# Placement of the down-projection weight's magnitude sums within the first batch's hand-ordered schedule

A Trainium2 kernel in Tile, reviewed for correctness before it was run.

## The reference

~~~python
import numpy as np
import jax
import jax.numpy as jnp
def _softmax(x, axis=-1):
    return jax.nn.softmax(x, axis=axis)
def _gelu(x):
    return jax.nn.gelu(x, approximate=True)
def _silu(x):
    return jax.nn.silu(x)
def _sigmoid(x):
    return jax.nn.sigmoid(x)
def _layernorm(x, axis=-1, eps=1e-05):
    m = jnp.mean(x, axis=axis, keepdims=True)
    v = jnp.var(x, axis=axis, keepdims=True)
    return (x - m) / jnp.sqrt(v + eps)
def _scatter_add(tgt, idx, src, axis=0):
    return tgt.at[idx].add(src)
def _segment_sum(src, seg, n):
    return jax.ops.segment_sum(src, seg, n)
kernel_name = 'mk_cond_seq_d1_seqx_r2_8b4419'
def setup_inputs(seed: int=0):
    np.random.seed(seed)
    _w = jnp.asarray
    def _rec_inputs():
        import jax
        import jax.numpy as jnp
        _rk = jax.random.key(seed)
        x = -0.0003929 + 0.9999 * jax.random.normal(jax.random.fold_in(_rk, 1), (4, 1024, 512), jnp.float32)
        _lenS = 1024 - jax.random.randint(jax.random.fold_in(_rk, 7), (4,), 0, max(1, 1024 // 4) + 1, jnp.int32)
        _lenS2 = 1024 - jax.random.randint(jax.random.fold_in(_rk, 8), (4,), 0, max(1, 1024 // 4) + 1, jnp.int32)
        cond_256 = -0.0209273 + 1.04763 * jax.random.normal(jax.random.fold_in(_rk, 11), (4, 128), jnp.float32)
        return (x, cond_256)
    x, cond_256 = _rec_inputs()
    def _L0_cond_setup():
        import jax, jax.numpy as jnp
        import numpy as np
        EPS = 1e-06
        def act_quant(x):
            scale = 127.0 / jnp.clip(jnp.max(jnp.abs(x), axis=-1, keepdims=True), 1e-05, None)
            return jnp.clip(jnp.round(x * scale), -128.0, 127.0) / scale
        def weight_quant(w):
            scale = 1.0 / jnp.clip(jnp.mean(jnp.abs(w)), 1e-05, None)
            return jnp.clip(jnp.round(w * scale), -1.0, 1.0) / scale
        key = jax.random.key(seed)
        k0, k1, k2, k3, k4 = jax.random.split(key, 5)
        B, S, D, FF, C = (4, 2048, 512, 2048, 128)
        return {'x': jax.random.normal(k0, (B, S, D), jnp.float32), 'cond': jax.random.normal(k1, (B, C), jnp.float32), 'norm_w': jax.random.normal(k2, (D, C), jnp.float32) * 0.02, 'up_w': jax.random.normal(k3, (2 * FF, D), jnp.float32) * 0.02, 'down_w': jax.random.normal(k4, (D, FF), jnp.float32) * 0.02}
    _L0_cond_all = _L0_cond_setup()
    _L0_cond_in = {k: v for k, v in _L0_cond_all.items() if k in ('norm_w', 'up_w', 'down_w')}
    del _L0_cond_all
    return {'x': x, 'cond_256': cond_256, 'L0_cond_norm_w': _L0_cond_in['norm_w'], 'L0_cond_up_w': _L0_cond_in['up_w'], 'L0_cond_down_w': _L0_cond_in['down_w']}
def reference(x, cond_256, L0_cond_norm_w, L0_cond_up_w, L0_cond_down_w):
    import jax
    import jax.numpy as jnp
    def _L0_cond_ref(x, cond, norm_w, up_w, down_w):
        import jax, jax.numpy as jnp
        import numpy as np
        EPS = 1e-06
        def act_quant(x):
            scale = 127.0 / jnp.clip(jnp.max(jnp.abs(x), axis=-1, keepdims=True), 1e-05, None)
            return jnp.clip(jnp.round(x * scale), -128.0, 127.0) / scale
        def weight_quant(w):
            scale = 1.0 / jnp.clip(jnp.mean(jnp.abs(w)), 1e-05, None)
            return jnp.clip(jnp.round(w * scale), -1.0, 1.0) / scale
        scale = cond @ norm_w.T + 1.0
        ms = jnp.mean(x * x, axis=-1, keepdims=True)
        h = x * (scale[:, None, :] * jax.lax.rsqrt(ms + EPS))
        u = h @ up_w.T
        val, gate = jnp.split(u, 2, axis=-1)
        h = val * jax.nn.gelu(gate, approximate=False)
        hq = h + jax.lax.stop_gradient(act_quant(h) - h)
        wq = down_w + jax.lax.stop_gradient(weight_quant(down_w) - down_w)
        y = hq @ wq.T
        return y + x
    x = _L0_cond_ref(x, cond_256, L0_cond_norm_w, L0_cond_up_w, L0_cond_down_w)
    return x
_drawn_inputs = setup_inputs
def setup_inputs(seed=0):
    import zlib
    import numpy as np
    out = dict(_drawn_inputs(seed))
    spreads = {}
    factors = {}
    for name, (base, spread) in spreads.items():
        noise = np.random.default_rng([zlib.crc32(name.encode()), seed]).standard_normal(out[name].shape)
        drawn = base * np.exp(spread * noise) if base else spread * noise
        out[name] = jnp.asarray(drawn.astype(out[name].dtype))
    for name, factor in factors.items():
        out[name] = (out[name] * factor).astype(out[name].dtype)
    return out
~~~

## The kernel before

This version passed the check below.

Parts that the change does not touch are left out, as marked.

~~~python
from contextlib import ExitStack
from itertools import islice, zip_longest
import concourse.bass as bass
import concourse.tile as tile
from concourse import bass_isa, mybir
from concourse.masks import make_identity
from concourse._compat import with_exitstack
F32 = mybir.dt.float32
F16 = mybir.dt.float16
BF16 = mybir.dt.bfloat16
F8 = mybir.dt.float8e4
I32 = mybir.dt.int32
AF = mybir.ActivationFunctionType
ALU = mybir.AluOpType
AX = mybir.AxisListType
PSUM = bass.MemoryType.PSUM
P = 128
EXPONENT = 0x7F800000
MAGIC = 1.5 * 2.0**23
EPS = 1e-6
W_UP = 2.0**12
X_UP = 2.0**8
C_ALL = 7
PLACE = {4: 0, 5: 1, 6: 2, 2: 3, 3: 4, 0: 5, 1: 6}
Y_FROM, Y_TO = 3, 5
W_AT = {
# ... lines 27 to 39 left out
):
    nc = tc.nc
    PE, ACT, DVE, POOL, SP = nc.tensor, nc.scalar, nc.vector, nc.gpsimd, nc.sync
    B, S, D = x.shape
    C = cond.shape[1]
    FF = down_w.shape[1]
    TOK = 512
    HALF = D // 2
    NA = TOK // P
    NK = D // P
    NJ = FF // P
# ... lines 51 to 53 left out
    cpool = ctx.enter_context(tc.tile_pool(name="const", bufs=1))
    sm = ctx.enter_context(tc.tile_pool(name="small", bufs=2))
    wpool = ctx.enter_context(tc.tile_pool(name="work", bufs=2))
    psum = ctx.enter_context(tc.tile_pool(name="psum", bufs=2, space=PSUM))
    ident = cpool.tile([P, P], F32, name="ident")
    neghalf = cpool.tile([P, 4], F32, name="neghalf")
    DVE.memset(neghalf, -0.5)
    emask = cpool.tile([P, 2], I32, name="emask")
    DVE.memset(emask, EXPONENT)
    undo = cpool.tile([P, 4], F32, name="undo")
# ... lines 64 to 66 left out
    unmagic = cpool.tile([P, 1], F32, name="unmagic")
    DVE.memset(unmagic, -MAGIC)
    one = cpool.tile([P, 1], F32, name="one")
    DVE.memset(one, 1.0)
    ones = one.to_broadcast([P, P])
    R = cpool.tile([P, 2, NA * 2048], F32, name="R")
    M_AT = NA * C_ALL * HALF
    NSLOT = NJ + 2
    H = cpool.tile([P, NSLOT, 2, TOK], F32, name="H")
    wd = cpool.tile([P, 2, 4, NJ // 2, P], BF16, name="wd")
    wd8 = wd.bitcast(F8).rearrange("p c k j (o y) -> p c k j o y", y=2)
    SXY = cpool.tile([P, 2, 7, 2, HALF], F16, name="SXY")
# ... lines 79 to 100 left out
    XP = R[:, 0, 0:4096].bitcast(F16)
    XP = XP.rearrange("p (l k t) -> p l k t", l=2, k=NK)
# ... lines 103 to 106 left out
    FAST = NJ - 2
# ... lines 108 to 120 left out
    def bank(tag, bufs, shape=None, name=None):
        return psum.tile(shape or [P, TOK], F32, name=name or tag, tag=tag, bufs=bufs)
    def po_bank(name, shape=None):
        return bank("po", 3, shape, name)
    scT = cpool.tile([P, NK, B], F32, name="scT")
    dx = cpool.tile([P, B], F32, name="dx")
    ux = cpool.tile([P, B], F32, name="ux")
# ... lines 128 to 160 left out
    def cond_largest(b0, b1):
# ... lines 162 to 164 left out
        mx = sm.tile([P, B], F32, name=f"mx_{b0}", tag="mx")[:, : b1 - b0]
# ... lines 166 to 173 left out
    def cond_range_steps(pm, b0, b1):
        n = b1 - b0
        dg = sm.tile([B, B], F32, name=f"dg_{b0}", tag="dg")[:n, :n]
        yield dg
        d4 = sm.tile([B, 1], F32, name=f"d4_{b0}", tag="d4")[:n]
# ... lines 179 to 200 left out
    def cond_rows():
        pr = po_bank("pr", [NK * B, P])
        PE.transpose(pr, scT.rearrange("p k b -> p (k b)"), ident)
        rows = sm.tile([NK * B, P], F32, name="rows", bufs=1)
        DVE.tensor_copy(rows, pr)
        SP.dma_start(out=rows_dram, in_=rows)
    def cond_load_scale(b):
        sc = wpool.tile([P, D], F32, name=f"sc_{b}", tag="sc", bufs=1)
# ... lines 209 to 215 left out
    sw = cpool.tile([P, NJ, 2], F32, name="sw")
    sg0 = sm.tile([P, NJ, 2], F32, name="sg_0", tag="sg")
    up_v = up_w.rearrange("(t j p) d -> j p t d", t=2, p=P)
    W_SLOT = {1: 12, 2: 13, 0: 14}
    W_EARLY = {3: 11, 4: 6, 5: 7, 6: 9, 7: 10, 8: 11}
    ROW_SLOT = {2: 16, 3: 8, 4: 15, 5: 16}
# ... lines 222 to 232 left out
    BY_SUM = 3
    def row_place(j):
        return H[:, ROW_SLOT.get(j, 15 + j % 2)]
    def w_largest(j, t0=0, t1=2):
        t = slice(t0, t1)
        am = sm.tile([P, 2], F32, name=f"wam_{j}_{t0}", tag="wam")[:, t]
# ... lines 239 to 245 left out
    def w_factor_steps(j, am, t0=0, t1=2):
# ... lines 247 to 253 left out
        if j not in iv:
            iv[j] = sm.tile([P, 2], F32, name=f"iv_{j}", tag="iv", bufs=3)
# ... lines 256 to 269 left out
    ROWS = 2
    LATE = 6
# ... lines 272 to 326 left out
    def s_parts(j):
        if j >= FAST:
            if j not in s_rows:
                s_rows[j] = [
                    wpool.tile([P, 2, 2, HALF], F16, name=f"s_rows_{j}_{n}", tag="xr") for n in range(2)
# ... lines 332 to 380 left out
    wmean = cpool.tile([P, 1], F32, name="wmean")
    wsc = cpool.tile([P, 1], F32, name="wsc")
    wsum = cpool.tile([P, 2 * NK], F32, name="wsum")
    HF = FF // 2
    ND = 2 * NK
# ... lines 386 to 392 left out
    def d_sum(n):
        jk = wpool.tile([P, HF], BF16, name=f"djk_{n}", tag="gm", bufs=1)
        ACT.activation(jk, d_part(n), AF.Abs, accum_out=wsum[:, n : n + 1])
    def d_total():
        part = sm.tile([P, 1], F32, name="wpart", bufs=1)
# ... lines 398 to 406 left out
    def d_fetch(n):
        if n == 2:
            v = H[:, NJ].rearrange("p h t -> p (h t)")
        else:
            tag = ("xn", "xt", None, "nx", "xn", "xt", "nx", "xn")[n]
            v = wpool.tile([P, HF], F32, name=f"dn_{n}", tag=tag, bufs=1)
# ... lines 413 to 417 left out
    def d_sign(n):
        y = n % 2
        if y == 0:
            tn[n // 2] = wpool.tile([P, HF], BF16, name=f"tn_{n}", tag="xr")
# ... lines 422 to 428 left out
    D_SUMS = [("T1", "B12", "B11"), ("T2", "B22", "T1"), ("T3", "B22", "B12"), ("T4", "B21", "T2")]
# ... lines 430 to 436 left out
    class Tokens:
        def __init__(self, b, a, at=None, nx_at=None):
            self.b, self.a = b, a
            if at is None:
                if b == 1 and a % 2:
                    v = wpool.tile([P, 2 * TOK], F32, name=f"xa_{b}_{a}", tag="am", bufs=1)
                    self.xn = v.rearrange("p (h d) -> p h d", h=2)
                else:
                    self.xn = wpool.tile([P, 2, D], F32, name=f"xn_{b}_{a}", tag="xn", bufs=1)
                self.xt = wpool.tile([P, 4, HALF], F32, name=f"xt_{b}_{a}", tag="xt", bufs=1)
# ... lines 447 to 453 left out
        def norm(self):
            b, a = self.b, self.a
            jk = self.xt.rearrange("p (h n) d -> p h (n d)", h=2)
            ssq = sm.tile([P, 2], F32, name=f"ssq_{b}_{a}", tag="ssq")
            self.rs = sm.tile([P, 2], F32, name=f"rs_{b}_{a}", tag="rs")
# ... lines 459 to 489 left out
        def high(self):
            if self.nx_at is None:
                self.nx = wpool.tile(
# ... lines 493 to 509 left out
    TERMS = [(w, 1 - w, k) for w in (1, 0) for k in range(2)] + [(0, 0, k) for k in range(2)]
    FIRST = {0: (0, 0), 1: (2, 0), 2: (2, 1)}
# ... lines 512 to 542 left out
    TMP = [H[:, 5], H[:, 14], H[:, 4], H[:, 12], H[:, 8]]
# ... lines 544 to 553 left out
    def gains(b):
        sg[b] = sm.tile([P, NJ, 2], F32, name=f"sg_{b}", tag="sg")
# ... lines 556 to 562 left out
    WHOLE = 6
    def plain_half(j, h, between=nothing):
# ... lines 565 to 568 left out
        t1 = wpool.tile([P, TOK], F32, name=f"g_{j}_{h}", tag="t1")
# ... lines 570 to 574 left out
    def plain_first(between):
# ... lines 576 to 590 left out
        t1 = wpool.tile([P, TOK], F32, name="g_0_0", tag="t1")
# ... lines 592 to 596 left out
    ):
        up = g < B * NJ
        prev = live.pop(g - 1, None)
        def first_value():
            product(5, g, cur["A"], False, True)
            cur["t2"] = wpool.tile([P, TOK], F32, name=f"t2_{g}", tag="t2")
            ACT.copy(cur["t2"], cur["A"])
        if up:
# ... lines 605 to 612 left out
            cur["v"] = wpool.tile([P, TOK], F32, name=f"v_{g}", tag="v")
# ... lines 614 to 617 left out
            cur["t1"] = wpool.tile([P, TOK], F32, name=f"t1_{g}", tag="t1")
# ... lines 619 to 645 left out
    def pair_max(b, i, h):
# ... lines 647 to 651 left out
        def largest():
            gm.append(wpool.tile([P, TOK], F32, name=f"gm_{b}_{i}_{h}", tag="gm", bufs=1))
            DVE.tensor_reduce(gm[0], v, AX.X, ALU.max, apply_absolute_value=True)
        return [largest, lambda: DVE.tensor_tensor(m, m, gm[0], ALU.max)]
    ready = sm.tile([P, 1], F32, name="ready", bufs=1)
# ... lines 657 to 659 left out
    def am_tile(b):
        return wpool.tile([P, 2 * TOK], F32, name=f"am_{b}", tag="am", bufs=1)
# ... lines 662 to 674 left out
    FOLD = 16
    def token_row(h, am):
        few = sm.tile([P, TOK // FOLD], F32, name=f"few_{h}", tag="few")[:FOLD]
# ... lines 678 to 680 left out
    def token_fold(h, few):
        row = wpool.tile([P, TOK], F32, name=f"row_{h}", tag="gm", bufs=1)[0:1]
# ... lines 683 to 721 left out
    def down_load(b, h, a):
        xr = wpool.tile([P, D], F32, name=f"xr_{b}_{h}_{a}", tag="xr")
# ... lines 724 to 797 left out
            xr = self.xrs[h][:, c]
            DVE.scalar_tensor_tensor(xr, v, self.dq[:, n : n + 1], xr, ALU.mult, ALU.add)
    ctx.enter_context(tc.manual_schedule())
    start_t = sm.tile([P, 1], F32, name="start_t", bufs=1)
    eps = sm.tile([P, 1], F32, name="eps", bufs=1)
    DVE.memset(eps, EPS)
    ACT.dma_start(out=cn, in_=cond)
    SP.dma_start(out=nw, in_=norm_w.rearrange("(k p) c -> p k c", p=P))
    ACT.activation(start_t, one, AF.Sqrt)
    X0 = H[:, 4:8].rearrange("p s h d -> p (s h) d")
    def first_load(n, m=1):
        SP.dma_start(
            out=X0[:, n : n + m],
            in_=xf[n * P : (n + m) * P, :].rearrange("(s p) d -> p s d", p=P),
        )
    ssq0 = sm.tile([P, 8], F32, name="ssq0", bufs=1)
    rs0 = sm.tile([P, 8], F32, name="rs0", bufs=1)
    def first_sum(n, eng=ACT):
        v, j, a = X0[:, n], junk[:, n % 4], ssq0[:, n : n + 1]
        if eng is ACT:
            ACT.activation(j, v, AF.Square, accum_out=a)
        else:
            eng.scalar_tensor_tensor(j, v, 1.0, v, ALU.mult, ALU.mult, accum_out=a)
    def rsqrt_root(n, m):
        z = sm.tile([P, m], F32, name=f"newton_{n}", bufs=1)
        ACT.activation(z, ssq0[:, n : n + m], AF.Sqrt, scale=1.0 / D, bias=eps)
        return z
    def rsqrt_steps(n, m, z):
        t, y = ssq0[:, n : n + m], rs0[:, n : n + m]
        ms = sm.tile([P, m], F32, name=f"mean_sq_{n}", bufs=1)
        DVE.reciprocal(y, z)
        yield
        DVE.tensor_scalar(ms, t, 1.0 / D, EPS, ALU.mult, ALU.add)
        yield
        DVE.tensor_tensor(z, y, y, ALU.mult)
        yield
        DVE.scalar_tensor_tensor(z, z, -0.5, ms, ALU.mult, ALU.mult)
        yield
        DVE.scalar_tensor_tensor(y, z, 1.5, y, ALU.add, ALU.mult)
    def first_scale(n, eng):
        r = rs0[:, n : n + 1]
        if eng is ACT:
            ACT.activation(X0[:, n], X0[:, n], AF.Copy, scale=r)
        else:
            eng.tensor_scalar(X0[:, n], X0[:, n], r, 1.0, ALU.mult, ALU.mult)
    def first_turn(n, pts):
        for k in range(NK):
            c = (n % NA) * P
            PE.transpose(pts[k][:, c : c + P], X0[:, n, k * P : (k + 1) * P], ident)
    def first_high(h, k, pt):
        c = slice(h * TOK, (h + 1) * TOK)
        ACT.activation(XP[:, 0, k, c], pt, AF.Copy, scale=scT[:, k, 0:1])
    def first_low(h, k, pt, eng=DVE):
        c = slice(h * TOK, (h + 1) * TOK)
        eng.scalar_tensor_tensor(
            XP[:, 1, k, c], pt, scT[:, k, 0:1], XP[:, 0, k, c], ALU.mult, ALU.subtract
        )
    def keep_warm(n):
        pz = bank("A", 2, name="pz")
        for i in range(n):
            PE.matmul(pz, warm[:, :P], warm, start=True, stop=True)
    first_load(0, 2)
    first_load(2, 2)
    w_load(0)
    first_load(4, 2)
    first_load(6, 2)
    w_load(1)
    w_load(2)
    keep_warm(3)
    pc = cond_first_row()
    cond_turn()
    keep_warm(5)
    cond_scale(0, pc)
    mx = cond_largest(0, 1)
    pm = cond_over(mx, 0, 1, "A")
    first_sum(0)
    first_sum(1, DVE)
    root = rsqrt_root(0, 2)
    cond_scale_rest()
    keep_warm(4)
    steps = cond_range_steps(pm, 0, 1)
    dg = next(steps)
    next(steps)
    next(steps)
    in_turn(rsqrt_steps(0, 2, root), steps)
    pd = cond_spread(dg, 0, 1, "A")
    keep_warm(7)
    first_sum(2)
    first_sum(3, DVE)
    am = w_largest(0, 1, 2)
    root = rsqrt_root(2, 2)
    factor = w_factor_steps(0, am, 1, 2)
    in_turn(rsqrt_steps(2, 2, root), islice(factor, 2))
    first_scale(0, ACT)
    first_scale(1, ACT)
    in_turn(factor)
    first_scale(3, DVE)
    first_scale(2, ACT)
    w_scale(0, (1,))
    cond_undo(pd, 0, 1)
    ptx = [po_bank(f"ptx_0_{k}") for k in range(3)] + [bank("A", 2, name="ptx_0_3")]
    for n in (0, 1, 3, 2):
        first_turn(n, ptx)
    w_turn(0, [bank("E", 2, name=f"pw_0_{t}") for t in (1, 0)], (1,))
    w_range(0, 0, 1)
    first_high(0, 0, ptx[0])
    w_high(0, (1,))
    w_scale(0, (0,))
    first_sum(4, DVE)
    w_low(0, (1,))
    w_gain(0)
    first_high(0, 1, ptx[1])
    first_high(0, 2, ptx[2])
    first_high(0, 3, ptx[3])
    first_sum(5)
    w_range(1)
    w_gain(1)
    w_scale(1, (0,))
    first_low(0, 0, ptx[0])
    def second_part():
        w_turn(0, ts=(0,))
        w_high(0, (0,))
        w_low(0, (0,))
        w_scale(1, (1,))
        first_sum(6)
        first_sum(7)
        first_low(0, 1, ptx[1])
        first_low(0, 2, ptx[2])
        rsqrt(ssq0[:, 4:8], rs0[:, 4:8], DVE)
        first_low(0, 3, ptx[3])
        ACT.activation(start_t, neghalf[:, 0:1], AF.Gelu)
    D_SUM = {0: (4, 5), 1: (6, 7), 2: (2, 3), 3: (0, 1)}
    D_LATE = [
        ((0, "x"), d_round, 2), ((0, "x"), d_sign, 2), ((0, "y"), d_round, 3),
        ((1, "x"), d_sign, 3), ((1, "x"), d_round, 4), ((1, "y"), d_sign, 4),
        ((2, "x"), d_round, 5), ((2, "x"), d_sign, 5), ((2, "y"), d_round, 6),
        ((3, "x"), d_sign, 6), ((3, "x"), d_round, 7), ((3, "y"), d_sign, 7),
    ]
    D_MOVES = {
        0: ((d_turn, 0),),
        1: ((d_turn, 1), (d_fetch, 6)),
        2: ((d_turn, 2), (d_fetch, 7)),
        4: ((d_turn, 3),),
    }
    T0_STEPS = {
        (1, 1): [
            lambda: t0_whole(0, 0, 0), lambda: t0_whole(1, 0, 1),
            lambda: t0_sum(2, 1, 0, ALU.subtract),
        ],
        (2, 0): [
            lambda: t0_whole(3, 2, 1), lambda: t0_sum(3, 3, 1, ALU.subtract),
            lambda: t0_sum(0, 3, 0, ALU.add),
        ],
        (2, 1): [lambda: t0_whole(1, 2, 0), lambda: t0_sum(4, 1, 0, ALU.subtract)],
        (3, 0): [
            lambda: t0_high(3, 3), lambda: t0_high(0, 2),
            lambda: t0_low(2, 1), lambda: t0_low(3, 3), lambda: t0_low(0, 2),
        ],
        (5, 1): [lambda: t0_high(4, 0), lambda: t0_low(4, 0)],
    }
    D_MEAN = 4
    TOKENS = {5: 0, 7: 1, 9: 2, 11: 3}
    LARGEST = {
        4: ((0, 0), (0, 1)), 5: ((1, 0), (1, 1)), 7: ((2, 0), (2, 1)), 9: ((3, 0), (3, 1)),
        13: ((4, 0), (4, 1)), 14: ((5, 0), (5, 1)), 15: ((6, 0), (6, 1)),
    }
    toks = {}
    def largest(j):
        for i, h in LARGEST.get(j, ()):
            for f in pair_max(0, i, h):
                f()
    def next_tokens(j):
        if j in TOKENS:
            toks[j] = toks[j + 1] = Tokens(1, TOKENS[j])
            toks[j].load()
    def t0_steps(j, h):
        for f in T0_STEPS.get((j, h), ()):
            f()
    def s_all(j):
        s_high(j)
        s_low(j, POOL)
        s_spill(j)
    def first_batch(j, sc):
        if j + 2 <= LATE:
            w_load(j + 4)
        if j >= 3:
            next_tokens(j + 2)
        t = toks.get(j)
        odd = t is not None and j not in TOKENS
        ahead = j + 2 >= FAST
        n = j + 2
        rows = LATE <= n < NJ
        if j + 1 < LATE:
            s_sums(j + 1)
        elif rows:
            s_sums(n, DVE if n >= FAST else POOL)
        if j + 3 < NJ:
            w_range(j + 3)
            w_gain(j + 3)
        plain_half(j, 0)
        if j == D_MEAN:
            part = d_total()
        largest(j)
        t0_steps(j, 1)
        if n < LATE:
            w_scale(n)
            w_rows(n)
        if j + 1 < LATE:
            s_all(j + 1)
        if j + 2 == FAST:
            s_high(FAST)
            s_low(FAST, POOL)
            s_turn(FAST)
        if j == 12:
            d_fetch(0)
        if t and not odd:
            t.norm()
        if t and not odd:
            t.scale(sc)
            if j < 11:
                t.sums()
        if j + 2 > LATE and j + 5 < NJ:
            w_load(j + 5)
        if odd:
            t.high()
            t.low(DVE)
        if odd and j + 2 < FAST:
            t.turn()
        plain_half(j, 1)
        t0_steps(j, 2)
        if j + 2 == FAST:
            s_spill(FAST)
        if j + 2 > FAST:
            s_high(j + 2)
            s_low(j + 2, POOL)
            s_turn(j + 2)
            d_fetch(1)
            s_spill(j + 2)
            toks[j - 1].turn()
        if j == 3:
            pd = cond_spread(dg, 1, B, "po")
            cond_undo(pd, 1, B)
            cond_rows()
        if j == D_MEAN:
            d_mean(part)
        own = rows and j + 1 >= LATE and not ahead
        rows = rows and not ahead
        def next_rows():
            if LATE <= j + 3 < NJ:
                w_scale(j + 3)
                w_rows(j + 3)
        if odd:
            next_rows()
        if own:
            s_high(n)
            s_low(n, POOL)
        if j == 11:
            t.sums()
        if not odd:
            next_rows()
        if own:
            s_spill(n)
        elif rows:
            s_sums(n)
            s_all(n)
            w_load(j + 5)
        for n in D_SUM.get(j, ()):
            d_sum(n)
        if j == NJ - 3:
            s_load_x(NJ)
            s_load_y(NJ)
            gains(1)
    def first_fast(j):
        last = j == NJ - 1
        def x():
            if last:
                d_round(1)
                d_sign(0)
            else:
                d_round(0)
        def y():
            if last:
                d_sign(1)
        def z():
            largest(j)
        slot(j, x, y, z)
        if last:
            s_load_x(j + 2)
            d_fetch(4)
            d_fetch(5)
        else:
            d_fetch(2)
            d_fetch(3)
    def second_slot():
        w_turn(1)
        w_high(1)
        first_scale(4, ACT)
        first_scale(5, DVE)
        w_low(1)
    def other_half():
        ptx = [po_bank(f"ptx_1_{k}") for k in range(3)] + [bank("A", 2, name="ptx_1_3")]
        for n in range(NA, 2 * NA):
            first_turn(n, ptx)
        for k in range(NK):
            first_high(1, k, ptx[k])
            first_low(1, k, ptx[k])
    plain_first({6: second_part, 16: second_slot})
    w_load(3)
    for n in range(4, ND):
        d_load(n)
    for n in (2, 3):
        d_load(n)
    first_scale(6, ACT)
    first_scale(7, DVE)
    w_range(2)
    w_gain(2)
    plain_half(1, 0, other_half)
    w_load(4)
    w_load(5)
    s_sums(0)
    w_scale(2)
    w_range(3)
    w_gain(3)
    w_rows(2)
    s_all(0)
    s_sums(1)
    plain_half(0, 1)
    w_scale(3)
    mx = cond_largest(1, B)
    w_rows(3)
    s_all(1)
    s_sums(2)
    t0_steps(1, 1)
    plain_half(1, 1)
    w_range(4)
    w_gain(4)
    t0_high(2, 1)
    w_scale(4)
    t0_steps(2, 0)
    for n in D_SUM[0]:
        d_sum(n)
    plain_half(2, 0)
    pm = cond_over(mx, 1, B, "po")
    w_load(6)
    for n in (0, 1):
        d_load(n)
    w_range(5)
    w_gain(5)
    dg = cond_range(pm, 1, B)
    w_rows(4)
    s_all(2)
    s_sums(3)
    t0_steps(2, 1)
    for n in D_SUM[1]:
        d_sum(n)
    plain_half(2, 1)
    t0_steps(3, 0)
    s_all(3)
    for n in D_SUM[2]:
        d_sum(n)
    for j in range(3, FAST):
        if j == 4:
            sc = cond_load_scale(1)
        if j == 5:
            cond_bring(1, sc)
        first_batch(j, sc if j >= 4 else None)
    for j in range(FAST, NJ):
        first_fast(j)
    PIECES = [
        (0, 0), (0, 1), (1, 0), (1, 1), (2, 0), (2, 1), (3, 1), (4, 1), (5, 1), (6, 1), (7, 1),
        (3, 0), (4, 0), (5, 0), (6, 0), (7, 0),
    ]
    BY_VECTOR = {(0, 0), (0, 1), (1, 0), (4, 0), (6, 0), (7, 0), (7, 1)}
    DOWN = {10: 0, 11: 1, 12: 2, 13: 3}
    SLOT_US = 9.07
    PAIR_US = 6.2 - 5.1
    D_SUM_AT = {(1, 9): ((0,), (2,)), (1, 10): ((1, 3), ())}
    D_SUM_US = 2.3
    OWN_US = 3.0
    class Filler:
        def __init__(self):
            self.items = []
        def add(self, slot, cost, f, due=None):
            self.items.append((slot, cost, f, due))
        def run(self, now, budget):
            n = 0
            while n < len(self.items):
                slot, cost, f, due = self.items[n]
                assert due is None or now <= due, (now, due)
                if slot > now or (cost > budget and due != now):
                    n += 1
                    if slot <= now:
                        break
                    continue
                del self.items[n]
                budget -= cost
                f(now)
            return budget
    AFTER = {"x": "y", "y": "z"}
    def after(now, n=1):
        j, p = now
        for _ in range(n):
            j, p = (j, AFTER[p]) if p in AFTER else (j + 1, "x")
        return j, p
    def add_pair(dve, act, b, i, h, at, then=None):
        steps = pair_max(b, i, h)
        for n, f in enumerate(steps):
            def go(now, f=f, last=n == len(steps) - 1):
                f()
                if last and then:
                    then(now)
            dve.add(at, 1.25 if n == 0 else 0.72, go)
    def add_pieces(dve, act, b, s, pieces, at):
        for i, h in pieces:
            slot = min(2 * i + 2, min(DOWN) - (2 if h else 1))
            def go(now, i=i, h=h, slot=slot):
                quant_scale(b, i, h, s)
                if (i, h) in BY_VECTOR:
                    quant_round(b, i, h)
                else:
                    act.add(after(now), 1.05, lambda now: quant_up(b, i, h), (slot, "y"))
                    act.add(after(now), 1.05, lambda now: quant_down(b, i, h), (slot, "y"))
            cost = 1.29 + (0.8 if (i, h) in BY_VECTOR else 0)
            dve.add(at, cost, go, (slot, "z" if (i, h) in BY_VECTOR else "x"))
    spare = []
    def old_places(a):
        if a == 0:
            v = wpool.tile([P, 2, D], F32, name="sq_0", tag="xn", bufs=1)
            u = wpool.tile([P, 4, HALF], F32, name="sr_0", tag="xt", bufs=1)
            u = u.rearrange("p n d -> p (n d)")
            spare.append(u[:, D:])
            return v[:, 0], v[:, 1], u[:, :D]
        if a == 1:
            v = wpool.tile([P, C_ALL, 2, HALF], F16, name="sq_1", tag="nx", bufs=1)
            v = v.rearrange("p c l d -> p (c l d)").bitcast(F32)
            return [v[:, n * D : (n + 1) * D] for n in range(3)]
        v = h_slots(B * NJ, 2).rearrange("p s h t -> p (s h) t")
        spare.append(v[:, 3])
        return [v[:, n] for n in range(3)]
    state = {}
    for b in range(1, B):
        dve, act = Filler(), Filler()
        if b > 1:
            gains(b)
        am = am_tile(b - 1)
        dq = state[b - 1] = sm.tile([P, 2 * NA], F32, name=f"dq_{b}", tag="dq")
        if b == 1:
            for at, f, n in D_LATE:
                act.add(at, 1.1, lambda now, f=f, n=n: f(n))
        last_pair = NJ // 2 - 1
        for h in range(2):
            add_pair(
                dve, act, b - 1, last_pair, h, (0, "xz"[h]),
                lambda now, h=h: token_max(b - 1, h, am),
            )
        for h in range(2):
            for cost, f in token_scale(h, am):
                dve.add((1, "x"), cost, lambda now, f=f: f())
        add_pieces(dve, act, b - 1, am, PIECES, (2, "x"))
        for i in range(NJ // 2 - 1):
            for h in range(2):
                add_pair(dve, act, b, i, h, (2 * i + 3, "x"))
        steps = {}
        pairs = {}
        if b + 1 < B:
            sc = cond_load_scale(b + 1)
            bring = lambda b=b, sc=sc: cond_bring(b + 1, sc)
            steps[1, "z"] = [(bring, (0.4, 0))]
            p0 = b * NJ + 12
            plan = [
                (None, p0, ((6, "z"), (7, "x"), (7, "y"), (9, "y"), (10, "x"), (10, "z"))),
                (p0 + 4, None, ((9, "y"), (10, "x"), (10, "y"), (11, "y"), (12, "x"), (12, "x"))),
                (None, None, ((10, "y"), (11, "x"), (11, "y"), (13, "x"), (13, "y"), (13, "z"))),
                (p0 + 2, p0 + 4, ((9, "z"), (12, "x"), (12, "y"), (14, "x"), (14, "y"), (14, "z"))),
            ]
            for a, (at, nx_at, places) in enumerate(plan):
                def make(a=a, at=at, nx_at=nx_at, b=b):
                    toks[a] = Tokens(b + 1, a, at, nx_at)
                    toks[a].load()
                fs = [
                    make,
                    lambda a=a: toks[a].norm(),
                    lambda a=a, sc=sc: toks[a].scale(sc),
                    lambda a=a: toks[a].high(),
                    lambda a=a: toks[a].low(DVE),
                    lambda a=a: toks[a].turn(),
                ]
                costs = ((0, 0), (0, 1.6), (0, 1.5), (0, 2.1), (2.6, 0), (0, 0))
                for place, f, c in zip(places, fs, costs):
                    steps.setdefault(place, []).append((f, c))
        for j in range(NJ):
            g = b * NJ + j
            down = b + 1 < B and j in DOWN
            if down:
                pair, a = pairs[j], DOWN[j]
                xrs = [down_load(b - 1, h, a) for h in range(2)]
            early_sums, late_sums = D_SUM_AT.get((b, j), ((), ()))
            left = SLOT_US + PAIR_US * down - OWN_US + 0.4
            more = D_SUM_US * len(late_sums) + 0.7 * (j + 1 == min(DOWN) and b + 1 < B)
            left -= D_SUM_US * len(early_sums) + more
            mine = {p: [sum(c[e] for _, c in steps.get((j, p), ())) for e in range(2)] for p in "xyz"}
            left -= sum(mine[p][0] for p in "xyz")
            act_left = {"x": 2.7, "y": 2.2 if down or b == 1 and j in (5, 6) else 1.1, "z": 0}
            def run(p):
                nonlocal left
                for f, _ in steps.get((j, p), ()):
                    f()
                if p == "x":
                    cap = min(left, 3.9 - mine["x"][0] - (0 if down else mine["y"][0] + more))
                    left -= cap - dve.run((j, p), cap)
                elif p == "z":
                    left = dve.run((j, p), left)
                if p != "z":
                    act.run((j, p), act_left[p] - mine[p][1])
            def early():
                if down:
                    pair.first([po_bank(f"po_{b}_{a}_{n}") for n in range(3)])
                    pair.sums(None, h_slots(g)[:, 0, 1])
                d_sums(early_sums)
            def next_pair():
                if b + 1 < B and j + 1 in DOWN:
                    pairs[j + 1] = Pair(b - 1, DOWN[j + 1])
                    pairs[j + 1].sum1(h_slots(g + 1)[:, 0, 0])
            def more_sums():
                next_pair()
                d_sums(late_sums)
            mid = [nothing] * 3
            if j + 1 == min(DOWN):
                mid[0] = more_sums
            if down:
                mid = [
                    lambda: (next_pair(), pair.third(xrs, dq), d_sums(late_sums)),
                    pair.fourth,
                    lambda: (loads(), pair.fifth()),
                ]
            def loads():
                if NJ + 2 <= g + 2 < B * NJ:
                    moves = D_MOVES.get(j, ()) if b == 1 else ()
                    s_load_x(
                        g + 2, [lambda f=f, n=n: f(n) for f, n in moves]
                    )
                if NJ + 1 <= g + 1 < B * NJ:
                    s_load_y(g + 1)
            if b + 1 == B and j in DOWN and DOWN[j] < 3:
                pairs[DOWN[j]] = Pair(b - 1, DOWN[j])
                places = old_places(DOWN[j])
                pairs[DOWN[j]].sum1(places[0])
                pairs[DOWN[j]].sums(*places[1:])
            if j == 4:
                token_turn(b - 1, am)
            if j == 5:
                bring_dq = token_undo(b - 1, dq)
            if j == 6:
                bring_dq()
            if j == NJ - 1:
                get_ready()
            elif b == 1 and j == 0:
                get_ready()
            slot(g, lambda: run("x"), lambda: run("y"), lambda: run("z"), early, mid)
            if not down:
# ... lines 1358 to 1361 left out
    dq = sm.tile([P, 2 * NA], F32, name="dq_end", tag="dq")
    last = NJ // 2 - 1
    XO = SXY.rearrange("p s c w f -> p (s c w f)").bitcast(F32)
    OLD_AT = {(0, 1): 1792, (1, 1): 2304, (0, 2): 2816, (1, 2): 0, (0, 3): 512}
# ... lines 1366 to 1416 left out
    XR = R[:, (b - 1) % 2, 0 : 2 * NA * D].rearrange("p (n d) -> p n d", d=D)
# ... lines 1418 to 1480 left out
_INS = ["x", "cond_256", "L0_cond_norm_w", "L0_cond_up_w", "L0_cond_down_w"]
_OUTS = [((4, 1024, 512), "float32")]
def kernel(**inputs):
# ... lines 1484 to 1490 left out
    for name in _INS:
        a = _np.ascontiguousarray(inputs[name])
        arrays[f"in_{name}_dram"] = a
        args.append(nc.dram_tensor(f"in_{name}_dram", a.shape, _mybir.dt.from_np(a.dtype), kind="ExternalInput").ap())
    for i, (shape, dtype) in enumerate(_OUTS):
        dt = _mybir.dt.from_np(_np.dtype(dtype))
        args.append(nc.dram_tensor(f"out_{i}_dram", shape, dt, kind="ExternalOutput").ap())
# ... lines 1498 to 1503 left out
~~~

## The change

The kernel needs the mean of |down_w| before it can quantise that matrix, and it collects the mean on ScalarE as eight partial sums, slipped between the plain products of the first batch. This version moves the pair for parts 2 and 3 from the gap before slot 3 to the middle of slot 3, just after its first half product. The ScalarE work of `plain_half(3, 0)` then no longer queues behind two 1024-column Abs passes. All eight sums still exist before `d_total()` in slot 4.

~~~diff
--- before.py
+++ after.py
@@ -994,8 +994,10 @@
         if j + 3 < NJ:
             w_range(j + 3)
             w_gain(j + 3)
         plain_half(j, 0)
+        for m in D_SUM[2] if j == 3 else ():
+            d_sum(m)
         if j == D_MEAN:
             part = d_total()
         largest(j)
         t0_steps(j, 1)
@@ -1152,10 +1154,8 @@
         d_sum(n)
     plain_half(2, 1)
     t0_steps(3, 0)
     s_all(3)
-    for n in D_SUM[2]:
-        d_sum(n)
     for j in range(3, FAST):
         if j == 4:
             sc = cond_load_scale(1)
         if j == 5:
~~~

## The check

The check is the build for the chip, then a run in the instruction-level simulator with its race detector on. The run must end, and the outputs must be finite and agree with the reference within bounds. The ways it can end:

A. it passes
B. a data race: two accesses to the same memory (SBUF, PSUM or DRAM) that nothing orders, a PSUM bank conflict among them
C. a semaphore race: a wait that different increments can meet, or an increment or clear that is not ordered with a wait and can change what the wait sees
D. deadlock or hang: instructions wait on each other for ever, whether the build finds the cycle, the simulator stops, or the run times out
E. NaN or inf turns up in an output or on the way
F. wrong values: finite, but they differ from the reference by more than the check allows
G. a read of memory that was never written or still holds another tile's data, or an access out of bounds
H. the build refuses the kernel: no space, an operand or instruction that the hardware rules do not allow, or a check of the builder such as low-precision accumulation
I. the chip stops the program with an error

## The review, before the run

The schedule is manual, so the order of the text is the order of each queue. The change moves `d_sum(2)` and `d_sum(3)` later on ScalarE. They now follow `w_load(7)`, `next_tokens(5)`, `s_sums(4)`, `w_range(6)`, `w_gain(6)` and `plain_half(3, 0)`. Nothing else moves.

**Count of sums.** `D_SUM[0]` and `D_SUM[1]` run before the loop. `D_SUM[2]` now runs only under `if j == 3`. `D_SUM[3]` runs through `D_SUM.get(j, ())` at the end of slot 3. The loop starts at 3, so key 2 is never met there. Columns 4, 5, 6, 7, 2, 3, 0, 1 of `wsum` are each written once. `part = d_total()` runs in slot 4 (`D_MEAN = 4`), after all of them. No column is read unwritten.

**Scratch `djk`.** Tag "gm" has one slot, `[P, HF]` BF16 = 2 KiB, the same size as its other users. Those users are `pair_max` (first `LARGEST` key is 4) and `token_fold` (later still). Between `djk_7` and `djk_0` only `djk_2` and `djk_3` take the slot, in the same order as before. Each is released by a ScalarE instruction earlier in the same queue, so no slot cycle arises.

**Source data, the place to distrust.** `d_part(2)` and `d_part(3)` are filled by `d_load` during slot 0 and must survive six more calls. A write there would be ordered correctly, yet the Abs would sum foreign data. The definition of `d_part` is not shown, so each writer has to be weighed:
- `w_load(7)` goes to `H[:, 10]` by `W_EARLY`. This is the first visible use of that slot, so the old order cannot exclude a clash.
- `next_tokens(5)` builds `Tokens(1, 0)`, which takes the "xn" and "xt" tiles. If parts 2 and 3 were tiles of those tags, the load would need a slot whose last reader comes later, and would wait for it.
- `s_sums(4)`: `s_sums(2)` and `s_sums(3)` already ran between the load and the old sum. A scratch that is fixed or alternates by parity is therefore proven disjoint.
- `w_range(6)` and `w_gain(6)`: the calls for 3, 4 and 5 ran in the same window before.
- `plain_half(3, 0)` writes its half of H slot 3 and a "t1" tile. Only a part kept in `H[:, 3]` would suffer.

Size suggests the answer. `HF` is 1024 fp32 and there are 8 parts, 8192 in all, exactly one half of `R`, `[P, 2, NA * 2048]`. `XP` occupies the first half. The other half belongs to batch 1, whose first `toks[...].turn()` comes in slot 6. `d_part` is also called as a function of `n` for a fixed place, whereas `d_fetch` allocates tiles explicitly. On that reading no moved-over call touches the parts. This is an inference, not a quoted line.

**Lifetime after the sum.** Parts 0 and 1 are still summed at the end of slot 3, later than the new place of 2 and 3. If all parts share one region, that region already had to last that long.

**Hang.** `d_sum` waits on old DMAs and on earlier ScalarE work. `plain_half(3, 0)` does not need `wsum`. All dependencies point backwards in program order.

**Races and PSUM.** The moved instructions touch only SBUF, and the generated semaphores cover them. `accum_out` columns are disjoint and written by one engine.

**Python.** `for m in D_SUM[2] if j == 3 else ():` parses as a conditional iterable. It uses `m`, so `n = j + 2` keeps its value for `if n < LATE`, `s_high(n)` and `s_sums(n)`. `D_SUM` is defined before the call.

**Numerics.** Same function, operands and per-column sums. The reduction in `d_total` is unchanged.

Chances: A 78, B 2, C 1, D 6, E 1, F 8, G 2, H 1, I 1.

Forecast: A

## The result

The version passed the check.

## An earlier try

An earlier version of this change produced NaN or inf:

~~~text
NonfiniteError: H_80 has 17220 nonfinite elements, 13.1378173828125%
~~~

From that version to this one:

~~~diff
--- before.py
+++ after.py
@@ -989,20 +989,20 @@
         rows = LATE <= n < NJ
         if j + 1 < LATE:
             s_sums(j + 1)
         elif rows:
             s_sums(n, DVE if n >= FAST else POOL)
         if j + 3 < NJ:
             w_range(j + 3)
             w_gain(j + 3)
         plain_half(j, 0)
-        for n in D_SUM[2] if j == 3 else ():
-            d_sum(n)
+        for m in D_SUM[2] if j == 3 else ():
+            d_sum(m)
         if j == D_MEAN:
             part = d_total()
         largest(j)
         t0_steps(j, 1)
         if n < LATE:
             w_scale(n)
             w_rows(n)
         if j + 1 < LATE:
             s_all(j + 1)
~~~

## Which parts matter

Each of these was run through the same check:

- the change without its part at lines 998 to 998 (from `if j == D_MEAN:`) of the kernel before: read memory that it had not written, or went out of bounds ("RuntimeError: Attempt to read data for sbuf tensor wsum_108 (id: 23) accessed memory that's partially uninitialized")
- the change without its part at lines 1156 to 1157 (from `for n in D_SUM[2]:`) of the kernel before: passed the check

## Why

**The loop variable.** `first_batch` sets `n = j + 2`, and the code just below the new lines reads it: `if n < LATE:` guards `w_scale(n)` and `w_rows(n)`. The passing version loops with `m`, so on the trip j = 3 the value is still 5, and tile 5 of the up weight gets its scale and its rows.

The earlier try had `for n in D_SUM[2] if j == 3 else ():` and differs in nothing else shown. `D_SUM[2]` is `(2, 3)`, so that loop leaves n = 3. Since 3 < `LATE` (6) also holds, the guard passes silently. `w_scale(3)` and `w_rows(3)`, already run before the loop, are issued again, and `w_scale(5)` and `w_rows(5)` are not issued on the only trip where n is 5. The `w_scale(j + 3)` in `next_rows` starts at tile 6.

The run reported `H_80 has 17220 nonfinite elements, 13.1378173828125%`. The ratio gives 131072 elements, which is the size of one `[P, 2, TOK]` slot of `H`.

Which slot, and how the wrong index becomes NaN, is not settled. Row 5 belongs in slot 16 (`ROW_SLOT`), which row 2 used before. A second `w_rows(3)` would go to slot 8, which is also `TMP[4]`. The bodies of these helpers are left out.

On trip 3 the flags were safe in either version. `rows = LATE <= n < NJ` is evaluated before the new loop, when n is 5, and is false, so `own` is false too. The older `for n in D_SUM.get(j, ()):` also rebinds n, but nothing after it in the function reads n.

**The count of sums.** The deletion and the insertion are not symmetric.
- With the old lines deleted and no insertion, the run stopped on `wsum_108` as `partially uninitialized`. The loop `for j in range(3, FAST)` never meets key 2 through `D_SUM.get`, so columns 2 and 3 had no other writer.
- With both the old and the new lines present, the check passed. Columns 2 and 3 were then each given their sum twice from the same part. This fits `accum_out` replacing the column and not adding to it; an added second sum would count two of eight parts twice and raise the mean.

The order against the reader is plain. The new sums are issued on trip 3, parts 0 and 1 at the end of trip 3, and `part = d_total()` on trip 4 (`D_MEAN = 4`).

**The source data.** The sum now runs after `w_load(7)`, `next_tokens(5)`, `s_sums(4)`, `w_range(6)`, `w_gain(6)` and `plain_half(3, 0)`. If one of these wrote over parts 2 or 3, the semaphores would order the write and the mean would be wrong. The pass makes this unlikely, since the mean sets the rounding thresholds of `down_w`. The placement itself is in lines left out.

**The scratch.** `djk_2` and `djk_3` use tag "gm" with `bufs=1`. They stay between `djk_7` and `djk_0`. `pair_max` does not take the tag before trip 4, because the first key of `LARGEST` is 4. No user was reordered in that slot.

Whether the move gains any time is not shown.

## On a chip

The Abs passes still sit between products in the Gelu phase; the Trainium skill's "ScalarE: Activation LUTs" lists abs as a filler in every table set, so the move should need no extra table load. Whether the new order is faster on a chip rests on nothing shown, and no run on a chip is shown.

## The review in hindsight

The forecast was right. The deciding step was the Python check: "It uses `m`, so `n = j + 2` keeps its value for `if n < LATE`". The earlier try, with `n` in that place, failed with nonfinite values. The count of `wsum` columns was also right: the run without the insertion failed on unwritten `wsum`.

There is one remark and one small flaw. The same sentence also names `s_high(n)` and `s_sums(n)`, which is true, but on trip 3 neither is reached after the new lines: `rows` was computed with n = 5 and is false, and `own` with it. Only the `if n < LATE` block could have gone wrong there.

The review also says "`XP` occupies the first half" of `R`. The line `XP = R[:, 0, 0:4096].bitcast(F16)` takes 4096 of the 8192 columns of `R[:, 0]`, so the argument from size about where the parts live is weaker than it reads. It was marked as an inference, and no run above contradicts its conclusion.

## What to carry to other kernels

When a line is moved into the body of a long function, list the local names it rebinds and every later read of them in that body. In the earlier try a reused loop name kept a guard true with the wrong index, and the visible result was nonfinite data in a buffer the moved line never names. When work moves between straight-line code and a loop, count for each key which trips run it: with the old call gone and no new one, the reader met unwritten columns.
